# A change to a kernel

A Trainium2 kernel in raw Bass. Each change is traced through the code before it is run; then its result is given, and at the end why.

## The inputs

From the reference program:

~~~python
kernel_name = 'mk_decoder_preln_d4_seqx_r4_181b19'
~~~

The reference program's inputs, by name, type and shape:

~~~text
x: float32 [2, 512, 256]
ctx_1024: float32 [2, 1024, 256]
fside_BxSxS2_0: float32 [2, 512, 1024]
mask_BxS2_if1: int32 [2, 1024]
mask_BxSxS2_ik1: int32 [2, 512, 1024]
L0_attn_ln1_w: float32 [256]
L0_attn_ln1_b: float32 [256]
L0_attn_conv_w: float32 [256, 1, 4]
L0_attn_conv_b: float32 [256]
L0_attn_qk_w: float32 [256, 256]
L0_attn_v_w: float32 [256, 256]
L0_attn_g_w: float32 [256, 256]
L0_attn_g_b: float32 [256]
L0_attn_o_w: float32 [256, 256]
L0_attn_onorm_w: float32 [256]
L0_attn_onorm_b: float32 [256]
L0_attn_gamma_attn: float32 [16, 1, 1]
L0_attn_ln2_w: float32 [256]
L0_attn_ln2_b: float32 [256]
L0_attn_gate_w: float32 [1024, 256]
L0_attn_up_w: float32 [1024, 256]
L0_attn_down_w: float32 [256, 1024]
L0_attn_gamma1: float32 [256]
L0_attn_gamma2: float32 [256]
L0_ffn_A: float32 [6, 100, 16]
L0_ffn_B: float32 [6, 16, 256]
L0_ffn_w_gate: float32 [256, 6]
L0_ffn_wt_w: float32 [256, 256]
L0_ffn_wt_b: float32 [256]
L0_ffn_wd_w: float32 [256, 256]
L0_ffn_wd_b: float32 [256]
L0_ffn_scale: float32 [1]
L1_attn_time_mix_k: float32 [256]
L1_attn_time_mix_v: float32 [256]
L1_attn_time_mix_r: float32 [256]
L1_attn_W_k: float32 [256, 256]
L1_attn_W_v: float32 [256, 256]
L1_attn_W_r: float32 [256, 256]
L1_attn_W_o: float32 [256, 256]
L1_attn_time_decay: float32 [256]
L1_attn_time_first: float32 [256]
L1_xattn_W0: float32 [256, 256]
L1_xattn_W1: float32 [256, 256]
L1_ffn_w1: float32 [1024, 256]
L1_ffn_b1: float32 [1024]
L1_ffn_w2: float32 [256, 1024]
L1_ffn_b2: float32 [256]
L2_attn_w_qkv: float32 [3072, 256]
L2_attn_w_proj: float32 [256, 1024]
L2_attn_b_proj: float32 [256]
L2_xattn_wq_k: float32 [256, 256]
L2_xattn_wq_b: float32 [256]
L2_xattn_wk_k: float32 [256, 256]
L2_xattn_wk_b: float32 [256]
L2_xattn_wv_k: float32 [256, 256]
L2_xattn_wv_b: float32 [256]
L2_xattn_wo_k: float32 [256, 256]
L2_xattn_wo_b: float32 [256]
L2_ffn_Win: float32 [256, 64]
L2_ffn_bin_: float32 [64]
L2_ffn_W1: float32 [64, 16]
L2_ffn_b1: float32 [64, 16]
L2_ffn_W2: float32 [64, 16]
L2_ffn_b2: float32 [64]
L2_ffn_Wout: float32 [64, 256]
L2_ffn_bout: float32 [256]
L3_attn_W_attn: float32 [256, 768]
L3_attn_b_attn: float32 [768]
L3_attn_W_proj: float32 [256, 256]
L3_attn_b_proj: float32 [256]
L3_attn_temperature: float32 [1]
L3_xattn_Wq: float32 [1024, 256]
L3_xattn_bq: float32 [1024]
L3_xattn_Wk: float32 [1024, 256]
L3_xattn_bk: float32 [1024]
L3_xattn_Wv: float32 [1024, 256]
L3_xattn_bv: float32 [1024]
L3_xattn_Wo: float32 [256, 1024]
L3_xattn_bo: float32 [256]
L3_ffn_W1: float32 [1024, 256]
L3_ffn_b1: float32 [1024]
L3_ffn_W2: float32 [256, 1024]
L3_ffn_b2: float32 [256]
~~~

## The kernel

This version passes the check below. Parts that the changes do not touch are left out, as marked.

~~~python
from contextlib import ExitStack
import concourse.bass as bass
import concourse.mybir as mybir
import numpy as np
from concourse.alu_op_type import AluOpType as OP
ACT = mybir.ActivationFunctionType
AX = mybir.AxisListType
F32 = mybir.dt.float32
# ... lines 9 to 14 stand in the diff
K = 1024
DC = D // P
FF = 1024
FC = FF // P
# ... lines 19 to 22 left out
FMIN = float(np.finfo(np.float32).min)
FEPS = float(np.finfo(np.float32).eps)
ROUND = 12582912.0
FX = 4096.0
# ... lines 27 to 32 stand in the diff
          "L1_attn_time_mix_k", "L1_attn_time_mix_v", "L1_attn_time_mix_r", "L1_attn_time_decay",
          "L1_attn_time_first", "L1_ffn_b2", "L2_attn_b_proj", "L2_xattn_wo_b", "L2_ffn_bout",
          "L3_attn_b_proj", "L3_xattn_bo", "L3_ffn_b2"]
VEC1024 = ["L1_ffn_b1", "L2_ffn_b1", "L3_ffn_b1"]
# ... lines 37 to 61 left out
    def up(self):
        self.line.n += self.line.step
        return self.line.sem, self.line.step
def view(t, off, *dims):
    n = int(np.prod(dims))
    ap = t[:, off:off + n]
    if len(dims) == 1:
        return ap
    names = "abcd"[:len(dims)]
    pat = "p (" + " ".join(names) + ") -> p " + " ".join(names)
    return ap.rearrange(pat, **{k: v for k, v in zip(names[1:], dims[1:])})
def half(n):
    return slice(n * S, (n + 1) * S)
class Kernel:
    LINES = dict(pe=24, dve=36, act=30, pool=16, dma=26)
    def __init__(self, nc, ctx, aps):
        self.nc, self.a = nc, aps
        self.pe, self.dve, self.act, self.pool, self.sp = nc.tensor, nc.vector, nc.scalar, nc.gpsimd, nc.sync
        self.lines = {e: [Line(ctx.enter_context(nc.semaphore(f"{e}_{i}")), 16 if e == "dma" else 1)
                          for i in range(n)] for e, n in self.LINES.items()}
        self.turn = dict.fromkeys(self.LINES, 0)
        self.stage_end = Signal(Line(ctx.enter_context(nc.semaphore("stage_end")), 1))
        self.stages = 0
        def sb(name, cols, dt=F32):
            return ctx.enter_context(nc.sbuf_tensor(name, [P, cols], dt))
        self.X = view(sb("resid", DC * NT), 0, DC, NT)
        self.Hn = view(sb("normed", DC * NT), 0, DC, NT)
        self.ctxK = view(sb("ctx_keys", 16 * D), 0, 16, D)
# ... lines 90 to 96 stand in the diff
        self.one = sb("mean_matrix", P)
        self.ones = sb("ones_matrix", P)
        self.iden = sb("identity", P)
        self.small = sb("small", 256)
        const = sb("constants", 3)
        self.eps, self.ln15, self.e9 = (const[:, j:j + 1] for j in range(3))
        self.ps = ctx.enter_context(nc.psum_tensor("ps", [P, 4096], F32))
    def signals(self, engine, n):
        lines = self.lines[engine]
        out = []
        for _ in range(n):
            out.append(Signal(lines[self.turn[engine] % len(lines)]))
            self.turn[engine] += 1
        return out
    def slot(self, i):
        return self.ps[:, i * 1024:(i + 1) * 1024]
    def bank(self, i):
        return self.ps[:, i * S:(i + 1) * S]
    def col(self, name, c=0):
        return self.vec[:, VCOL[name] + c:VCOL[name] + c + 1]
    def fence(self):
        self.stages += 1
        for e in (self.pe, self.dve, self.act, self.pool):
            e.drain().then_inc(*self.stage_end.up())
        for e in (self.pe, self.dve, self.act, self.pool, self.sp):
            e.wait_ge(*self.stage_end(4 * self.stages))
class Norm:
    def __init__(self, k, src, dst, sq, tmp, slots, w=None, b=None, put=None):
# ... lines 125 to 127 left out
        self.squared, self.logged, self.rstd = k.signals("act", 3)
# ... lines 129 to 144 left out
    def scalar(self, act):
        tmp = self.tmp
        for n in range(B):
            act.wait_ge(*self.centred(n + 1))
            act.activation(self.sq[:, :, half(n)], self.dst[:, :, half(n)], ACT.Square).then_inc(*self.squared.up())
# ... lines 150 to 156 stand in the diff
        k, dst = self.k, self.dst
        for w in free:
            dve.wait_ge(*w)
        for n in range(B):
            dve.wait_ge(*self.mean_done(n + 1))
            for c in range(DC):
                op = dve.tensor_tensor(dst[:, c, half(n)], self.src[:, c, half(n)], self.mean[:, half(n)], OP.subtract)
            op.then_inc(*self.centred.up())
        n_scaled = 0
        for n in range(B):
            dve.wait_ge(*self.rstd(n + 1))
            for c in range(DC):
                final = dst[:, c, half(n)] if self.put is None else self.put(c, n)
                if self.w is None:
                    op = dve.tensor_tensor(final, dst[:, c, half(n)], self.tmp[:, half(n)], OP.mult)
                    continue
                dve.tensor_tensor(dst[:, c, half(n)], dst[:, c, half(n)], self.tmp[:, half(n)],
                                  OP.mult).then_inc(*self.scaled.up())
                n_scaled += 1
                dve.wait_ge(*self.scaled(n_scaled))
                op = dve.tensor_scalar(final, dst[:, c, half(n)], k.col(self.w, c), k.col(self.b, c), OP.mult, OP.add)
            op.then_inc(*self.out.up())
def group(pe, ps, wT, src, kts, m, waits=()):
    for n in range(B):
        if waits:
            pe.wait_ge(*waits[n])
        for kt in range(kts):
            mm = pe.matmul(ps[:, half(n)], wT[:, kt, m * P:(m + 1) * P], src[:, kt, half(n)],
                           start=kt == 0, stop=kt == kts - 1)
    return mm
def l0_attn(k):
    a, A, Bt, w = k.a, k.WA, k.WB, k.work
    W = {n: view(A, i * 512, 2, 256) for i, n in enumerate(("qk", "v", "g", "o"))}
    Wg, Wu, Wd = view(A, 2048, 2, FF), view(A, 4096, 2, FF), view(A, 6144, FC, D)
    cosT, blk = view(Bt, 0, 2, S), view(Bt, 1024, P)
    tmp, sq, hin = view(w, 0, NT), view(w, K, 2, NT), view(w, 3 * K, 2, NT)
# ... lines 193 to 195 left out
    kk, v, gate = view(w, 7 * K, 2, NT), view(w, 9 * K, 2, NT), view(w, 11 * K, 2, NT)
# ... lines 197 to 200 left out
    norm = [tmp, view(w, 16 * K, NT)]
    kr, out, ao, x2 = xc, v, gate, hin
    h2, hid = view(w, 5 * K, 2, NT), view(w, 7 * K, FC, NT)
    sil = [view(w, 15 * K, NT), view(w, 16 * K, NT)]
    ln1 = Norm(k, k.X, hin, sq, tmp, (0, 1))
    ln2 = Norm(k, hin, k.Hn, sq, tmp, (2, 3), "L0_attn_ln1_w", "L0_attn_ln1_b", put=lambda c, n: hpad[:, c, n, 3:])
    ln3 = Norm(k, ao, k.Hn, sq, tmp, (2, 3), "L0_attn_onorm_w", "L0_attn_onorm_b")
# ... lines 208 to 211 left out
    tap, decay, floored, khat, state, memory, x2_done, hidden, mlp, resid = k.signals("dve", 10)
# ... lines 213 to 217 left out
    def tensor(pe):
# ... lines 219 to 223 left out
        for m in range(DC):
            group(pe, k.slot(m), W["qk"], xcf, DC, m).then_inc(*qk.up())
        group(pe, k.slot(2), W["v"], xcf, DC, 0).then_inc(*v_.up())
# ... lines 227 to 232 left out
        group(pe, k.slot(1), W["v"], xcf, DC, 1).then_inc(*v_.up())
        for m in range(DC):
            pe.wait_ge(*(v_out(1), floored(1))[m])
            group(pe, k.slot(2 + m), W["g"], xcf, DC, m).then_inc(*g_.up())
        pe.wait_ge(*memory(12))
        for m in range(DC):
            group(pe, k.slot(m), W["o"], out, DC, m).then_inc(*o_.up())
# ... lines 240 to 242 left out
        for m in range(FC):
            if m >= 2:
                pe.wait_ge(*silu(m - 1))
            group(pe, k.slot((2, 0)[m % 2]), Wg, h2, DC, m).then_inc(*gated.up())
            if m >= 2:
                pe.wait_ge(*hidden(m - 1))
            group(pe, k.slot((3, 1)[m % 2]), Wu, h2, DC, m).then_inc(*upped.up())
        pe.wait_ge(*hidden(FC))
# ... lines 251 to 256 stand in the diff
            act.wait_ge(*qk(m + 1))
            act.activation(kk[:, m, :], k.slot(m), ACT.Copy)
            act.activation(sq[:, m, :], k.slot(m), ACT.Square).then_inc(*qk_out.up())
        act.wait_ge(*v_(1))
        act.activation(v[:, 0, :], k.slot(2), ACT.Copy).then_inc(*v_out.up())
        for m in range(DC):
            act.wait_ge(*floored(m + 1))
            act.activation(norm[m], norm[m], ACT.Ln, scale=2.0 ** 30).then_inc(*n_log.up())
# ... lines 265 to 281 stand in the diff
                act.wait_ge(*hidden(m - 1))
            act.activation(sil[m % 2], k.slot((2, 0)[m % 2]), ACT.Silu).then_inc(*silu.up())
    def vector(dve):
        ln1.vector(dve)
# ... lines 286 to 288 left out
        for c in range(DC):
            dve.tensor_scalar(xc[:, c], hpad[:, c, :, 0:S], k.col("cw0", c), k.col("L0_attn_conv_b", c),
                              OP.mult, OP.add).then_inc(*tap.up())
            for j in range(1, 4):
                dve.wait_ge(*tap(4 * c + j))
                dve.scalar_tensor_tensor(out=xc[:, c], in0=hpad[:, c, :, j:j + S], scalar=k.col(f"cw{j}", c),
                                         in1=xc[:, c], op0=OP.mult, op1=OP.add).then_inc(*tap.up())
        dve.memset(ones, 1.0).then_inc(*decay.up())
        for c in range(DC):
            dve.wait_ge(*decay(1 + 3 * c))
            dve.tensor_scalar(gam, ones, k.col("gamma", c), None, OP.mult).then_inc(*decay.up())
# ... lines 300 to 338 left out
        for c in range(DC):
            dve.scalar_tensor_tensor(out=x2[:, c, :], in0=k.Hn[:, c, :], scalar=k.col("L0_attn_gamma1", c),
                                     in1=x2[:, c, :], op0=OP.mult, op1=OP.add).then_inc(*x2_done.up())
        ln4.vector(dve)
        for m in range(FC):
            dve.wait_ge(*silu(m + 1))
            dve.wait_ge(*upped(m + 1))
            dve.tensor_tensor(hid[:, m, :], k.slot((3, 1)[m % 2]), sil[m % 2], OP.mult).then_inc(*hidden.up())
        for m in range(DC):
            dve.wait_ge(*downed(m + 1))
            dve.scalar_tensor_tensor(out=x2[:, m, :], in0=k.slot(2 + m), scalar=k.col("L0_attn_gamma2", m),
                                     in1=x2[:, m, :], op0=OP.mult, op1=OP.add).then_inc(*mlp.up())
            dve.wait_ge(*mlp(m + 1))
            dve.tensor_tensor(k.X[:, m, :], k.X[:, m, :], x2[:, m, :], OP.add).then_inc(*resid.up())
# ... lines 353 to 369 left out
def l0_xattn(k):
    w = k.work
    sq, tmp = view(w, 0, 2, NT), view(w, 2 * K, NT)
    hid = [view(w, (3 + 4 * b) * K, 8, S) for b in range(B)]
    ln = Norm(k, k.X, k.Hn, sq, tmp, (0, 1))
    scored, mixed = k.signals("pe", 2)
    (gelu,) = k.signals("act", 1)
    (resid,) = k.signals("dve", 1)
    def tensor(pe):
        ln.tensor(pe)
        for b in range(B):
            pe.wait_ge(*ln.out(b + 1))
            for k2 in range(4):
# ... lines 383 to 388 stand in the diff
                    for c in range(DC):
                        mm = pe.matmul(ps[:, half(j)], k.ctxT[:, c, b * S2 + kt * P:b * S2 + (kt + 1) * P],
                                       k.Hn[:, c, half(b)], start=c == 0, stop=c == 1)
                mm.then_inc(*scored.up())
        for b in range(B):
            pe.wait_ge(*gelu(4 * b + 4 if b else 6))
            ps = k.slot(2 + b)
            for m in range(DC):
                for kt in range(8):
                    mm = pe.matmul(ps[:, half(m)], k.ctxK[:, b * 8 + kt, m * P:(m + 1) * P], hid[b][:, kt, :],
# ... lines 399 to 405 stand in the diff
            act.activation(hid[b][:, 2 * k2:2 * k2 + 2, :],
                           k.slot((i + 2) % 4).rearrange("p (a s) -> p a s", a=2),
                           ACT.Gelu_apprx_tanh).then_inc(*gelu.up())
    def vector(dve):
        ln.vector(dve)
        for b in range(B):
            dve.wait_ge(*mixed(b + 1))
            dve.tensor_tensor(k.X[:, :, half(b)], k.slot(2 + b).rearrange("p (c s) -> p c s", c=2),
                              k.X[:, :, half(b)], OP.add).then_inc(*resid.up())
# ... lines 415 to 417 left out
def l0_ffn(k):
    a, w, Bt = k.a, k.work, k.WB
# ... lines 420 to 424 left out
    sq, tmp = view(w, 0, 2, NT), view(w, 2 * K, NT)
    PT = view(w, 3 * K, E_, NT)
# ... lines 427 to 429 left out
    zb, ex, gd = view(w, 12 * K, 2, NT), view(w, 14 * K, 2, NT), view(w, 16 * K, 2, NT)
    sbias = view(k.small, 192, 2)
    TILES = NT // P
    ln = Norm(k, k.X, k.Hn, sq, tmp, (0, 1))
    (loaded,) = k.signals("dma", 1)
    token, value, logit, turn, delta, down = k.signals("pe", 6)
    exped, turned, grown, logged = k.signals("act", 4)
    token_out, value_out, pick, weighed, z_done, bias_done, guard, resid = k.signals("dve", 8)
# ... lines 438 to 442 left out
    def tensor(pe):
# ... lines 444 to 462 left out
        for it in range(TILES + 1):
            if it < TILES:
# ... lines 465 to 469 left out
                for o, lo, hi in ((0, 0, 500), (S, 500, n + E_)):
                    for c in range(DC):
                        mm = pe.matmul(ps[:, o:o + hi - lo], k.Hn[:, c, it * P:(it + 1) * P], tokg[:, c, lo:hi],
# ... lines 473 to 490 left out
                                   start=e == 0, stop=e == E_ - 1)
            mm.then_inc(*delta.up())
        pe.wait_ge(*turned(TILES))
# ... lines 494 to 499 stand in the diff
                act.wait_ge(*pick(8 * it + 8))
                if it >= 2:
                    act.wait_ge(*turn(it - 1))
                ps, s = k.slot(2 + it % 2), sm[it % 2]
                for e in range(E_):
                    o = e * L_ if e < 5 else S
                    act.activation(prob[it % 2][:, e * L_:(e + 1) * L_], ps[:, o:o + L_], ACT.Exp, scale=1.0 / 16,
                                   bias=s[:, 8 + e:9 + e], accum_out=s[:, 16 + e:17 + e]).then_inc(*exped.up())
            if it:
                j = it - 1
                act.wait_ge(*turn(j + 1))
                act.activation(PT[0:L_, :, j * P:(j + 1) * P],
                               k.slot(j % 2)[0:L_, 0:E_ * P].rearrange("p (e t) -> p e t", e=E_),
                               ACT.Copy).then_inc(*turned.up())
        act.wait_ge(*bias_done(1))
        for m in range(DC):
            act.wait_ge(*down(m + 1))
            act.activation(ex[:, m, :], k.slot(m), ACT.Exp, scale=k.col("L0_ffn_scale"),
                           bias=sbias[:, m:m + 1]).then_inc(*grown.up())
            act.wait_ge(*guard(2 * m + 2))
            act.activation(ex[:, m, :], ex[:, m, :], ACT.Ln).then_inc(*logged.up())
    def vector(dve):
# ... lines 522 to 533 left out
        for it in range(TILES):
# ... lines 535 to 539 left out
            dve.tensor_reduce(mx[:, 0:5], ps[:, 0:500].rearrange("p (e l) -> p e l", e=5), AX.X,
                              OP.max).then_inc(*pick.up())
            dve.tensor_reduce(mx[:, 5:6], ps[:, S:S + L_], AX.X, OP.max).then_inc(*pick.up())
            dve.tensor_reduce(mx[:, 6:7], gl, AX.X, OP.max).then_inc(*pick.up())
# ... lines 544 to 549 left out
            dve.tensor_reduce(m2, eq, AX.X, OP.max).then_inc(*pick.up())
# ... lines 551 to 558 left out
        for h in range(B):
            dve.wait_ge(*delta(h + 1))
            dve.tensor_tensor(zb[:, :, half(h)], k.slot(2 + h).rearrange("p (c s) -> p c s", c=2), k.Hn[:, :, half(h)],
                              OP.add).then_inc(*z_done.up())
        dve.tensor_scalar(sbias, k.vec[:, VCOL["L0_ffn_wd_b"]:VCOL["L0_ffn_wd_b"] + 2], k.col("L0_ffn_scale"), None,
                          OP.mult).then_inc(*bias_done.up())
        for m in range(DC):
# ... lines 566 to 569 left out
            dve.tensor_tensor(k.X[:, m, :], k.X[:, m, :], k.Hn[:, m, :], OP.add).then_inc(*resid.up())
            dve.wait_ge(*logged(m + 1))
            dve.wait_ge(*resid(2 * m + 1))
            dve.tensor_tensor(k.X[:, m, :], k.X[:, m, :], ex[:, m, :], OP.add).then_inc(*resid.up())
# ... lines 574 to 577 left out
def l1_attn(k):
    a, w, A, Bt = k.a, k.work, k.WA, k.WB
    W = {n: view(Bt, i * 512, 2, 256) for i, n in enumerate(("k", "v", "r", "o"))}
    hp = view(Bt, 2048, 2, B, S + 1)
    sq, tmp = view(w, 0, 2, NT), view(w, 2 * K, NT)
# ... lines 583 to 585 left out
    kk, v, r = (view(w, o * K, 2, NT) for o in (7, 9, 11))
# ... lines 587 to 594 left out
    ln = Norm(k, k.X, k.Hn, sq, tmp, (0, 1), put=lambda c, n: hp[:, c, n, 1:])
    (loaded,) = k.signals("dma", 1)
    k_, v_, r_, o_ = k.signals("pe", 4)
    k_out, v_out, r_out, uk_out, prev_exp, new_exp, old_exp, cur_exp, logged, inverse = k.signals("act", 10)
    keep, mix, peak, setup, prev, top, old, total, wkv, resid = k.signals("dve", 10)
# ... lines 600 to 602 left out
    def tensor(pe):
        ln.tensor(pe)
        pe.wait_ge(*loaded(1))
        for q, (n, done, slots) in enumerate((("k", k_, (2, 3)), ("v", v_, (0, 1)), ("r", r_, (2, 3)))):
            pe.wait_ge(*mix(4 * q + 4))
            for m in range(DC):
                if n == "r":
                    pe.wait_ge(*k_out(m + 1))
                group(pe, k.slot(slots[m]), W[n], flat[n], DC, m).then_inc(*done.up())
        pe.wait_ge(*v_out(2))
        pe.wait_ge(*wkv(12))
        for m in range(DC):
# ... lines 615 to 625 stand in the diff
        for c in range(DC):
            act.wait_ge(*prev(2 * c + 2))
            act.activation(sp[:, c], sp[:, c], ACT.Exp).then_inc(*prev_exp.up())
            act.wait_ge(*new_diff(c + 1))
# ... lines 630 to 634 left out
        for c in range(DC):
            act.wait_ge(*total(2 * c + 2))
            act.activation(uk[:, c], mx[:, c], ACT.Ln, bias=k.e9).then_inc(*logged.up())
        for c in range(DC):
            act.wait_ge(*logged(c + 1))
            act.activation(uk[:, c], uk[:, c], ACT.Exp, scale=-1.0).then_inc(*inverse.up())
    def vector(dve):
# ... lines 642 to 644 left out
        for q, n in enumerate("kvr"):
            col = VCOL["L1_attn_time_mix_" + n]
            dve.tensor_scalar(om[:, 2 * q:2 * q + 2], k.vec[:, col:col + 2], -1.0, 1.0, OP.mult,
                              OP.add).then_inc(*keep.up())
            for c in range(DC):
                dve.tensor_scalar(mixed[n][:, c], hp[:, c, :, 1:], k.col("L1_attn_time_mix_" + n, c), None,
# ... lines 651 to 660 left out
        for c in range(DC):
            if c:
                dve.wait_ge(*peak(3))
            dve.tensor_scalar(wb, ones, k.col("L1_attn_time_decay", c), None, OP.mult).then_inc(*peak.up())
# ... lines 665 to 669 left out
        for c in range(DC):
            p0, p1 = pb[:, c, :, 0:S], pb[:, c, :, 1:]
            dve.scalar_tensor_tensor(out=sp[:, c], in0=p0, scalar=k.col("L1_attn_time_decay", c), in1=p1, op0=OP.add,
                                     op1=OP.subtract).then_inc(*prev.up())
# ... lines 674 to 678 left out
            dve.tensor_tensor(so[:, c], p0, mx[:, c], OP.subtract).then_inc(*old.up())
# ... lines 680 to 705 left out
        for m in range(DC):
            dve.wait_ge(*o_(m + 1))
            dve.tensor_tensor(k.X[:, m, :], k.slot(m), k.X[:, m, :], OP.add).then_inc(*resid.up())
    def gpsimd(pool):
# ... lines 710 to 712 left out
        for c in range(DC):
            pool.tensor_tensor(sn[:, c], kb[:, c], pb[:, c, :, 1:], OP.subtract).then_inc(*new_diff.up())
            pool.wait_ge(*top(c + 1))
            pool.tensor_tensor(sc[:, c], uk[:, c], mx[:, c], OP.subtract).then_inc(*cur_diff.up())
# ... lines 717 to 729 left out
class Quantizer:
# ... lines 731 to 734 left out
    def largest(self, dve, src):
        dve.tensor_reduce(self.am, src, AX.X, OP.max, apply_absolute_value=True).then_inc(*self.done.up())
# ... lines 737 to 745 left out
    def round(self, dve, dst, tmp, src):
        dve.tensor_scalar(tmp, src, self.inv, ROUND, OP.mult, OP.add).then_inc(*self.done.up())
        dve.wait_ge(*self.done(4))
        dve.tensor_scalar(dst, tmp, ROUND, None, OP.subtract).then_inc(*self.done.up())
def l1_xattn(k):
# ... lines 751 to 763 left out
    w_ffn = [A[:, j * 2048:(j + 1) * 2048] for j in range(2)]
# ... lines 765 to 767 left out
    ln = Norm(k, k.X, u, sq, tmp, (0, 1))
# ... lines 769 to 771 left out
    masked, maxed, recip, added, resid = k.signals("dve", 5)
    cols = lambda i: [sm[:, o + i % 4:o + i % 4 + 1] for o in (0, 8, 16)]
# ... lines 774 to 779 left out
    def tensor(pe):
        ln.tensor(pe)
        pe.wait_ge(*w_in(1))
        pe.wait_ge(*ln.rstd(2))
# ... lines 784 to 838 left out
    def scalar(act):
        ln.scalar(act)
        for step in range(N + 2):
            i = step
            if i < N:
                hop, b, qt = units[i]
                if qt == 0:
                    act.wait_ge(*keyed(i // 4 + 1))
                    act.activation(key[:, :, half(b)], s_psum[key_slot(i // 4)].rearrange("p (c s) -> p c s", c=2),
                                   ACT.Copy).then_inc(*key_out.up())
# ... lines 849 to 852 left out
                act.activation(prob[i % 3], prob[i % 3], ACT.Exp, scale=-1.0, bias=nm, accum_out=su).then_inc(*exped.up())
            i = step - 1
            if 0 <= i < N:
                for hf in range(2):
# ... lines 857 to 859 left out
                    act.activation(PT[i % 2][:, 4 * hf:4 * hf + 4, :].rearrange("p k t -> p (k t)"), t_psum[hf],
                                   ACT.Copy).then_inc(*turned.up())
            i = step - 2
            if i >= 0:
# ... lines 864 to 867 left out
                act.activation(out[i % 2], o_psum, ACT.Copy, scale=cols(i)[2]).then_inc(*put.up())
    def vector(dve):
        ln.vector(dve)
        dve.wait_ge(*mask_in(1))
        dve.tensor_scalar(madd, mraw, 0.0, FMIN, OP.is_equal, OP.mult).then_inc(*masked.up())
        dve.wait_ge(*masked(1))
        for step in range(N + 3):
            if step in (4, 8):
                j = step // 4 - 1
                dve.wait_ge(*ffn_in(1))
                if j:
                    dve.wait_ge(*quant[0].done(5))
                quant[j].largest(dve, w_ffn[j])
                quant[j].scale(dve)
                quant[j].round(dve, w_int[j], A[:, 6144:8192], w_ffn[j])
            i = step
            if i < N:
                b = units[i][1]
                nm, su, rs = cols(i)
                dve.wait_ge(*scored(i + 1))
                if i >= 3:
                    dve.wait_ge(*turn(2 * (i - 3) + 2))
                if i >= 4:
                    dve.wait_ge(*exped(i - 3))
                dve.tensor_tensor_reduce(prob[i % 3], s_psum[score_slot(i)], madd[:, b, :], -1.0, BIG * 3e8, OP.add,
                                         OP.min, nm).then_inc(*maxed.up())
                dve.wait_ge(*exped(i + 1))
                if i >= 4:
                    dve.wait_ge(*put(i - 3))
                dve.reciprocal(rs, su).then_inc(*recip.up())
            i = step - 3
            if i >= 0:
                hop, b, qt = units[i]
                q0 = b * S + qt * P
                dve.wait_ge(*finished(i + 1))
                dve.tensor_tensor(u[:, :, q0:q0 + P], u[:, :, q0:q0 + P], f_psum.rearrange("p (c t) -> p c t", c=2),
                                  OP.add).then_inc(*added.up())
        dve.wait_ge(*added(N))
        dve.tensor_tensor(k.X, k.X, u, OP.add).then_inc(*resid.up())
# ... lines 907 to 914 left out
def l1_ffn(k):
    w, A, Bt = k.work, k.WA, k.WB
    W1q, W2q = (view(A, 4096 + j * K, K).bitcast(BF16) for j in range(2))
    W1v = W1q.rearrange("p (c f) -> p c f", c=2)
    W2v = W2q.rearrange("p (c f) -> p c f", c=FC)
    w_scale = [view(k.small, 200 + 4 * j, 4)[:, 1:2] for j in range(2)]
    sq, tmp = view(w, 0, 2, NT), view(w, 2 * K, NT)
# ... lines 922 to 924 left out
    hid, o = view(w, 4 * K, FC, NT), view(w, 0, 2, NT)
    am8 = view(k.small, 64, FC)
    hidq = view(w, 12 * K, 4 * K).bitcast(BF16).rearrange("p (c t) -> p c t", c=FC)
    UP = (2, 3, 0, 1)
    ln = Norm(k, k.X, k.Hn, sq, tmp, (0, 1))
    in_q, hid_q = Quantizer(k, view(k.small, 8, 4)), Quantizer(k, view(k.small, 12, 4))
    up, down = k.signals("pe", 2)
    (gelu,) = k.signals("act", 1)
    bias1, largest, rounded, bias2, scaled, resid = k.signals("dve", 6)
    def tensor(pe):
        ln.tensor(pe)
        pe.wait_ge(*in_q.done(5))
        for m in range(FC):
            if m >= 4:
                pe.wait_ge(*gelu(m - 3))
            group(pe, k.slot(UP[m % 4]), W1v, hq.rearrange("p (c t) -> p c t", c=2), DC, m).then_inc(*up.up())
        pe.wait_ge(*gelu(FC))
        for kt in range(FC):
            pe.wait_ge(*rounded(2 * kt + 2))
            for m in range(DC):
                for n in range(B):
                    mm = pe.matmul(k.slot(2 + m)[:, half(n)], W2v[:, kt, m * P:(m + 1) * P], hidq[:, kt, half(n)],
                                   start=kt == 0, stop=kt == FC - 1)
# ... lines 948 to 953 stand in the diff
            act.activation(hid[:, m, :], k.slot(UP[m % 4]), ACT.Gelu, scale=ss[:, 0:1],
                           bias=b1s[:, m:m + 1]).then_inc(*gelu.up())
    def vector(dve):
        ln.vector(dve)
        dve.wait_ge(*ln.out(2))
        in_q.largest(dve, k.Hn.rearrange("p c t -> p (c t)"))
        in_q.scale(dve)
        in_q.round(dve, hq, Bt[:, 4096:6144], k.Hn.rearrange("p c t -> p (c t)"))
        dve.tensor_tensor(ss[:, 0:1], w_scale[0], in_q.s, OP.mult).then_inc(*bias1.up())
        dve.wait_ge(*bias1(1))
        col = VCOL["L1_ffn_b1"]
        dve.tensor_scalar(b1s, k.vec[:, col:col + 8], ss[:, 0:1], None, OP.mult).then_inc(*bias1.up())
        for m in range(FC):
            dve.wait_ge(*gelu(m + 1))
            dve.tensor_reduce(am8[:, m:m + 1], hid[:, m, :], AX.X, OP.max,
                              apply_absolute_value=True).then_inc(*largest.up())
        dve.wait_ge(*largest(FC))
        hid_q.largest(dve, am8)
        hid_q.scale(dve)
        for kt in range(FC):
            tmp2 = Bt[:, (kt % 2) * K:(kt % 2 + 1) * K]
            if kt >= 2:
                dve.wait_ge(*rounded(2 * kt - 2))
            dve.tensor_scalar(tmp2, hid[:, kt, :], hid_q.inv, ROUND, OP.mult, OP.add).then_inc(*rounded.up())
            dve.wait_ge(*rounded(2 * kt + 1))
            dve.tensor_scalar(hidq[:, kt, :], tmp2, ROUND, None, OP.subtract).then_inc(*rounded.up())
        dve.tensor_tensor(ss[:, 1:2], w_scale[1], hid_q.s, OP.mult).then_inc(*bias2.up())
        dve.wait_ge(*bias2(1))
        col = VCOL["L1_ffn_b2"]
        dve.tensor_scalar(b2s, k.vec[:, col:col + 2], ss[:, 1:2], None, OP.mult).then_inc(*bias2.up())
        dve.wait_ge(*bias2(2))
        dve.wait_ge(*down(1))
        for m in range(DC):
            dve.tensor_scalar(o[:, m, :], k.slot(2 + m), ss[:, 1:2], b2s[:, m:m + 1], OP.mult,
                              OP.add).then_inc(*scaled.up())
            dve.wait_ge(*scaled(m + 1))
            dve.tensor_tensor(k.X[:, m, :], k.X[:, m, :], o[:, m, :], OP.add).then_inc(*resid.up())
# ... lines 991 to 997 left out
def l2_attn(k):
    a, w = k.a, k.work
    nh, rows, nk, G = 2, 64, S // P, MHA["L2_attn"]["groups"]
    q = [view(w, s * K, NT) for s in range(2)]
    kT = [view(w, (2 + s) * K, NT) for s in range(2)]
# ... lines 1003 to 1035 left out
    ln = Norm(k, k.X, k.Hn, view(w, 15 * K, 2, NT), view(w, 17 * K, NT), (0, 1))
# ... lines 1037 to 1039 left out
    ready, part_int, truncated, inverse, whole, turned_odd, out_int, fin_step, resid = k.signals("dve", 9)
# ... lines 1041 to 1049 left out
    def tensor(pe):
# ... lines 1051 to 1053 left out
        for step in range(-6, N + 10):
# ... lines 1055 to 1091 left out
            if step in chunk_at:
# ... lines 1093 to 1097 left out
                if what == "v":
                    for j in range(4):
                        for c in range(DC):
                            k0 = n * S + j * P
                            mm = pe.matmul(p_bank[:, j * P:(j + 1) * P], k.Hn[:, c, k0:k0 + P], W[g % 2][2][:, c, :],
                                           start=c == 0, stop=c == 1)
                else:
                    for c in range(DC):
                        mm = pe.matmul(p_bank, W[g % 2][what == "k"][:, c, :], k.Hn[:, c, half(n)], start=c == 0,
# ... lines 1107 to 1110 left out
        for n in range(B):
            for m in range(DC):
                for g in range(G):
                    mm = pe.matmul(k.bank(2 * n + m), wo[:, g, m * P:(m + 1) * P], oT[:, g, half(n)], start=g == 0,
# ... lines 1115 to 1120 stand in the diff
            i = step - 3
            if 0 <= i < N:
                act.wait_ge(*clipped(i + 1))
                if i >= 4:
# ... lines 1125 to 1142 left out
            if 0 <= i < N and i % 2 == 0:
# ... lines 1144 to 1148 left out
                act.activation(PT[j % 2][:, :, :, qt * P:(qt + 1) * P],
                               t_bank[0].bitcast(I16).rearrange("p (h k t) -> p h k t", h=nh, t=P), ACT.Identity,
                               scale=1.0 / FX, bias=back).then_inc(*turned_even.up())
# ... lines 1152 to 1158 left out
        for x in range(4):
            n, m = x // 2, x % 2
            act.wait_ge(*final(x + 1))
            act.activation(fy[:, x], k.bank(x), ACT.Identity, bias=b_fx[:, m:m + 1]).then_inc(*fin.up())
            act.activation(fsign[:, x], k.bank(x), ACT.Sign, bias=b_fx[:, m:m + 1]).then_inc(*fin_sign.up())
    def vector(dve):
        dve.memset(back, -float(OFFSET) / FX).then_inc(*ready.up())
        dve.tensor_copy(iden16, k.iden[:, :]).then_inc(*ready.up())
        col = VCOL["L2_attn_b_proj"]
        dve.tensor_scalar(b_fx, k.vec[:, col:col + 2], FX, None, OP.mult).then_inc(*ready.up())
# ... lines 1169 to 1266 left out
def thin_heads(k, name):
# ... lines 1268 to 1281 left out
    bias = [view(k.WB, (1 + z) * S, S) for z in range(2)]
# ... lines 1283 to 1313 left out
    ln = Norm(k, k.X, k.Hn, view(w, 4 * K, 2, NT), view(w, 6 * K, NT), (0, 1))
# ... lines 1315 to 1317 left out
    q_plain, rest1, low, tempered, neg, values, zeroed, maxed, inverse, weighed, turned_dve, put, resid = \
# ... lines 1319 to 1331 left out
    def sync(sp):
        sp.dma_start(k.extra[:, 0:2048], a["w_" + name]).then_inc(*loaded.up())
# ... lines 1334 to 1336 left out
        if grouped:
            sp.dma_start(G, a["group"].rearrange("b (q p) k -> p b q k", p=P)).then_inc(*field.up())
# ... lines 1339 to 1341 left out
        for m in range(DC):
            for which, scr, dst in (("q", scr_q, QP), ("k", scr_k, KP)):
# ... lines 1344 to 1347 left out
                sp.wait_ge(*low(parts_of(m, which)))
# ... lines 1349 to 1357 left out
    def tensor(pe):
# ... lines 1359 to 1454 left out
        for m in range(DC):
            group(pe, k.slot(2 + m), W[3], oT, DC, m).then_inc(*final.up())
    def scalar(act):
        ln.scalar(act)
        for x, (m, which, t0) in enumerate(CHUNKS):
            z = x % 3
            if which == "k":
                act.wait_ge(*part(x + 1))
                if x >= 3:
                    act.wait_ge(*low(x - 2))
                act.activation(rest[2 * z], k.slot(x % 4)[:, 0:S], ACT.Identity,
                               bias=bqk[:, 2 + m:3 + m]).then_inc(*k_plain.up())
            act.wait_ge(*plain(x))
            act.activation((QP if which == "q" else KP)[:, 0, m, t0:t0 + S], rest[2 * z], ACT.Copy).then_inc(*hi.up())
        act.wait_ge(*zeroed(2))
        for step in range(N + 8):
            j = step // 8 if step % 8 == 6 else -1
            if step == 0 or (step % 8 == 6 and j < H - 1):
# ... lines 1473 to 1477 left out
                act.activation(vh[j % 2][:, :, 0:dh], v[:, :, j * dh:(j + 1) * dh], ACT.Copy).then_inc(*picked.up())
# ... lines 1479 to 1487 left out
            if 0 <= i < N and i % 4 == 3:
# ... lines 1489 to 1492 left out
                act.activation(partial[u % 2], o_psum[0], ACT.Copy).then_inc(*gathered.up())
            i = step - 4
            if 0 <= i < N and not on_vector(i):
                n = n_keys(i)
                for o in range(0, n, S):
# ... lines 1498 to 1502 left out
                    act.activation(PT[i // 4 % 2][:, o // P:o // P + nt, i % 4 * P:(i % 4 + 1) * P],
                                   t_psum[e % 2][:, 0:nt * P].rearrange("p (k t) -> p k t", t=P),
                                   ACT.Copy).then_inc(*turned_act.up())
        for m in range(DC):
            act.wait_ge(*finished(m + 1))
            act.activation(oT[:, m, :], k.slot(m), ACT.Copy).then_inc(*fin.up())
    def vector(dve):
        if not grouped:
            dve.reciprocal(rt, k.col("L3_attn_temperature")).then_inc(*tempered.up())
# ... lines 1512 to 1516 left out
        for x, (m, which, t0) in enumerate(CHUNKS):
# ... lines 1518 to 1520 left out
            if which == "q":
                dve.wait_ge(*part(x + 1))
                if x >= 3:
                    dve.wait_ge(*low(x - 2))
# ... lines 1525 to 1527 left out
            dve.tensor_tensor(r, y, dst[:, 0, m, t0:t0 + S], OP.subtract).then_inc(*rest1.up())
            dve.wait_ge(*middle(x + 1))
            dve.tensor_tensor(dst[:, 2, m, t0:t0 + S], r, dst[:, 1, m, t0:t0 + S], OP.subtract).then_inc(*low.up())
# ... lines 1531 to 1540 left out
        dve.wait_ge(*low(len(CHUNKS)))
# ... lines 1542 to 1590 left out
        for m in range(DC):
            dve.wait_ge(*final(m + 1))
            dve.scalar_tensor_tensor(out=k.X[:, m, :], in0=k.slot(2 + m),
                                     scalar=k.col(name + ("_wo_b" if grouped else "_b_proj"), m), in1=k.X[:, m, :],
                                     op0=OP.add, op1=OP.add).then_inc(*resid.up())
    def gpsimd(pool):
        if not grouped:
            pool.memset(k.WB[:, 2 * K:6 * K], 0.0).then_inc(*cleared.up())
# ... lines 1599 to 1610 left out
        else:
            pool.wait_ge(*field(1))
            for head in range(H):
# ... lines 1614 to 1617 left out
                pool.tensor_scalar(bias[z], rel, slope[z], 1.0, OP.mult, OP.mult).then_inc(*biased.up())
# ... lines 1619 to 1623 left out
def l2_xattn(k):
    thin_heads(k, "L2_xattn")
def l3_attn(k):
    thin_heads(k, "L3_attn")
def l2_ffn(k):
# ... lines 1629 to 1631 left out
    s, hid, g2 = view(w, 3 * K, NT), view(w, 4 * K, FC, NT), view(w, 12 * K, NT)
    ln = Norm(k, k.X, k.Hn, view(w, 0, 2, NT), view(w, 2 * K, NT), (0, 1))
    (loaded,) = k.signals("dma", 1)
    gate, up, down, out = k.signals("pe", 4)
    gate_out, relu, down_out = k.signals("act", 3)
    (resid,) = k.signals("dve", 1)
# ... lines 1638 to 1642 left out
    def tensor(pe):
# ... lines 1644 to 1658 left out
        pe.wait_ge(*relu(FC))
# ... lines 1660 to 1662 left out
        mm.then_inc(*down.up())
# ... lines 1664 to 1668 left out
    def scalar(act):
        ln.scalar(act)
        act.wait_ge(*gate(1))
        act.activation(s[0:M], k.slot(2)[0:M], ACT.Identity, bias=k.col("L2_ffn_bin_")[0:M]).then_inc(*gate_out.up())
        for m in range(FC):
            act.wait_ge(*up(m + 1))
            act.activation(hid[:, m, :], k.slot((3 + m) % 4), ACT.Relu, bias=k.col("L2_ffn_b1", m)).then_inc(*relu.up())
        act.wait_ge(*down(1))
        act.activation(g2[0:M], k.slot(3)[0:M], ACT.Identity, bias=k.col("L2_ffn_b2")[0:M]).then_inc(*down_out.up())
    def vector(dve):
        ln.vector(dve)
        for m in range(DC):
            dve.wait_ge(*out(m + 1))
            dve.scalar_tensor_tensor(out=k.X[:, m, :], in0=k.slot(m), scalar=k.col("L2_ffn_bout", m), in1=k.X[:, m, :],
                                     op0=OP.add, op1=OP.add).then_inc(*resid.up())
# ... lines 1684 to 1687 left out
class Ternary:
# ... lines 1689 to 1692 left out
    def vector(self, dve, src, dst, tmp):
        n = P * 2048
        dve.tensor_reduce(self.am, src, AX.X, OP.add, apply_absolute_value=True).then_inc(*self.done.up())
        dve.wait_ge(*self.over_all(1))
        dve.tensor_scalar(self.s, self.al, 1.0 / n, 1e-8, OP.mult, OP.max).then_inc(*self.done.up())
        dve.wait_ge(*self.done(2))
        dve.reciprocal(self.inv, self.s).then_inc(*self.done.up())
        dve.wait_ge(*self.done(3))
        dve.tensor_scalar(tmp, src, self.inv, ROUND, OP.mult, OP.add).then_inc(*self.done.up())
        dve.wait_ge(*self.done(4))
        dve.tensor_scalar(tmp, tmp, ROUND, 1.0, OP.subtract, OP.min).then_inc(*self.done.up())
        dve.wait_ge(*self.done(5))
        dve.tensor_scalar(dst, tmp, -1.0, None, OP.max).then_inc(*self.done.up())
# ... lines 1706 to 1708 left out
def l3_xattn(k):
# ... lines 1710 to 1718 left out
    w_ffn = [k.WB[:, 2560 + 2048 * j:2560 + 2048 * (j + 1)] for j in range(2)]
# ... lines 1720 to 1738 left out
    ln = Norm(k, k.X, k.Hn, view(w, 12 * K, 2, NT), view(w, 14 * K, NT), (0, 1))
    tern = [Ternary(k, view(k.small, 200 + 4 * j, 4)) for j in range(2)]
# ... lines 1741 to 1743 left out
    q_out, v_out, maxed, inverse, turned_1, resid = k.signals("dve", 6)
# ... lines 1745 to 1747 left out
    def sync(sp):
        for g in range(G):
# ... lines 1750 to 1753 left out
            if g == 1:
                sp.dma_start(causal, a["causal"]).then_inc(*consts_in.up())
                sp.dma_start(wo, a["wo_L3_xattn"]).then_inc(*consts_in.up())
                sp.dma_start(k.WB[:, 2560:6656], a["w_l3_ffn"]).then_inc(*ffn_in.up())
    def tensor(pe):
# ... lines 1759 to 1821 left out
        for m in range(DC):
            group(pe, k.slot(m), wo, oT, G, m).then_inc(*final.up())
    def scalar(act):
        ln.scalar(act)
        for step in range(-6, N + 8):
            i = step - 8
            if 0 <= i < N and i % nk == nk - 1:
                j = i // nk
                act.wait_ge(*pv(j + 1))
                act.activation(oT[:, j // B, half(j % B)], o_bank, ACT.Copy).then_inc(*gathered.up())
            i = step - 1
            if 0 <= i < N:
                n = n_keys(i)
                for h in range(nh):
# ... lines 1836 to 1838 left out
                    act.activation(prob[i % NP][:, h, 0:n], prob[i % NP][:, h, 0:n], ACT.Exp, scale=-1.0,
                                   bias=minmax[i % 4][:, h:h + 1],
                                   accum_out=sums[i % 4][:, h:h + 1]).then_inc(*exped.up())
            if step - 1 in chunk_at:
                x = chunk_at[step - 1]
                g, what, n, _ = CHUNKS[x]
                if what == "k":
# ... lines 1846 to 1848 left out
                    act.activation(kT[g % 2][:, half(n)], p_bank, ACT.Identity,
                                   bias=weights[g % 2][:, 897:898]).then_inc(*k_out.up())
            i = step - 3
            if 0 <= i < N:
# ... lines 1853 to 1856 left out
                act.activation(PT[j % 2][:, 0, 0:nt, qt * P:(qt + 1) * P],
                               t_bank[0][:, 0:nt * P].rearrange("p (k t) -> p k t", t=P),
                               ACT.Copy).then_inc(*turned_0.up())
    def vector(dve):
        ln.vector(dve)
        for step in range(-6, N + 4):
# ... lines 1863 to 1872 left out
                    dve.tensor_tensor_reduce(prob[i % NP][:, h, 0:n], s_bank[i % 2][:, h, 0:n], causal[:, S - n:S], -1.0,
                                             BIG * 3e8, OP.add, OP.min, minmax[i % 4][:, h:h + 1]).then_inc(*maxed.up())
            if step in (6, 14):
                j = int(step == 14)
# ... lines 1877 to 1883 stand in the diff
                if i >= 4:
                    dve.wait_ge(*weighed(2 * i - 6))
                dve.reciprocal(recip[i % 4], sums[i % 4]).then_inc(*inverse.up())
            if step - 1 in chunk_at:
# ... lines 1888 to 1911 left out
        for m in range(DC):
            dve.wait_ge(*final(m + 1))
            dve.scalar_tensor_tensor(out=k.X[:, m, :], in0=k.slot(m), scalar=k.col("L3_xattn_bo", m),
                                     in1=k.X[:, m, :], op0=OP.add, op1=OP.add).then_inc(*resid.up())
    def gpsimd(pool):
        for step in range(N + 2):
            if step in (6, 14):
                tern[int(step == 14)].gpsimd(pool)
# ... lines 1920 to 1926 left out
    sync(k.sp)
    tensor(k.pe)
    scalar(k.act)
    vector(k.dve)
# ... lines 1931 to 1969 stand in the diff
        x_in, ctx_in = k.signals("dma", 2)
        (consts,) = k.signals("dve", 1)
        k.sp.dma_start(k.vec[:, :], a["vecs"]).then_inc(*x_in.up())
        k.sp.dma_start(k.iden[:, :], a["ident"]).then_inc(*x_in.up())
        k.sp.dma_start(k.X, a["xT"].rearrange("(c p) t -> p c t", p=P)).then_inc(*x_in.up())
# ... lines 1975 to 1981 left out
            e.wait_ge(*x_in(3))
            e.wait_ge(*consts(5))
        for s in stages:
# ... lines 1985 to 1992 stand in the diff
def kxm(w):
    k, m = w.shape
    return np.ascontiguousarray(w.reshape(k // P, P, m).transpose(1, 0, 2))
# ... lines 1996 to 2000 left out
def lay_out(i):
    f = np.float32
    o = {}
    o["xT"] = np.ascontiguousarray(i["x"].reshape(NT, D).T)
# ... lines 2005 to 2042 left out
    o["group"] = np.ascontiguousarray(i["fside_BxSxS2_0"])
# ... lines 2044 to 2093 left out
~~~

## The check

Each version is built for the chip and then run in the instruction-level simulator with its race detector on. The run must end, and the outputs must be finite and agree with the reference within bounds. A version can fail by a data race, a semaphore race, a deadlock, NaN or inf, wrong values, a read of memory that it has not written, or a refusal by the build. The simulator fills memory that was never written with NaN and refuses most reads of bytes that still belong to an earlier tile.

## Change 1, to the kernel above

~~~diff
--- before.py
+++ after.py
@@ -9,6 +9,7 @@
 BF16 = mybir.dt.bfloat16
 I32 = mybir.dt.int32
 I16 = mybir.dt.int16
+F32R = mybir.dt.float32r
 B, S, D, S2 = 2, 512, 256, 1024
 NT = B * S
 P = 128
@@ -27,6 +28,7 @@
 FXMAX = 8 * FX - 1
 HALF = 0.49998
 OFFSET = 256
+LN_EXP = "natural_log_exp_and_others"
 VEC256 = ["L0_attn_ln1_w", "L0_attn_ln1_b", "L0_attn_conv_b", "L0_attn_g_b", "L0_attn_onorm_w",
           "L0_attn_onorm_b", "L0_attn_ln2_w", "L0_attn_ln2_b", "L0_attn_gamma1", "L0_attn_gamma2",
           "cw0", "cw1", "cw2", "cw3", "gamma", "L0_ffn_wd_b",
@@ -90,7 +92,6 @@
         self.ctxT = view(sb("ctx_feat", DC * B * S2), 0, DC, B * S2)
         self.WA = sb("arena_a", 8192)
         self.WB = sb("arena_b", 8192)
-        self.work = sb("work", 19 * 1024)
         self.wst = [sb("head_weights", 3 * DC * P + P + 8), sb("head_weights_2", 3 * DC * P + P + 8)]
         self.extra = sb("extra", 2048)
         self.vec = sb("vecs", NVEC)
@@ -150,7 +151,6 @@
         for n in range(B):
             act.wait_ge(*self.var_done(n + 1))
             act.activation(tmp[:, half(n)], self.var[:, half(n)], ACT.Ln, bias=self.k.eps).then_inc(*self.logged.up())
-        for n in range(B):
             act.wait_ge(*self.logged(n + 1))
             act.activation(tmp[:, half(n)], tmp[:, half(n)], ACT.Exp, scale=-0.5).then_inc(*self.rstd.up())
     def vector(self, dve, free=()):
@@ -251,6 +251,7 @@
         for m in range(DC):
             group(pe, k.slot(2 + m), Wd, hid, FC, m).then_inc(*downed.up())
     def scalar(act):
+        act.preload_act_table_set(LN_EXP)
         ln1.scalar(act)
         ln2.scalar(act)
         for m in range(DC):
@@ -265,17 +266,20 @@
         for m in range(DC):
             act.wait_ge(*n_log(m + 1))
             act.activation(norm[m], norm[m], ACT.Exp, scale=-0.5, bias=k.ln15).then_inc(*n_inv.up())
+        act.preload_act_table(ACT.Sigmoid)
         act.wait_ge(*v_(2))
         act.activation(v[:, 1, :], k.slot(1), ACT.Copy).then_inc(*v_out.up())
         for m in range(DC):
             act.wait_ge(*g_(m + 1))
             act.activation(gate[:, m, :], k.slot(2 + m), ACT.Sigmoid,
                            bias=k.col("L0_attn_g_b", m)).then_inc(*g_out.up())
+        act.preload_act_table_set(LN_EXP)
         for m in range(DC):
             act.wait_ge(*o_(m + 1))
             act.activation(ao[:, m, :], k.slot(m), ACT.Copy).then_inc(*o_out.up())
         ln3.scalar(act)
         ln4.scalar(act)
+        act.preload_act_table(ACT.Silu)
         for m in range(FC):
             act.wait_ge(*gated(m + 1))
             if m >= 2:
@@ -383,6 +387,8 @@
                 i = 4 * b + k2
                 if i >= 4:
                     pe.wait_ge(*gelu(i - 3))
+                if i == 3:
+                    pe.wait_ge(*ln.logged(2))
                 ps = k.slot((i + 2) % 4)
                 for j in range(2):
                     kt = 2 * k2 + j
@@ -399,7 +405,9 @@
                                    start=kt == 0, stop=kt == 7)
             mm.then_inc(*mixed.up())
     def scalar(act):
+        act.preload_act_table_set(LN_EXP)
         ln.scalar(act)
+        act.preload_act_table(ACT.Gelu_apprx_tanh)
         for i in range(8):
             act.wait_ge(*scored(i + 1))
             b, k2 = divmod(i, 4)
@@ -494,6 +502,7 @@
         for m in range(DC):
             group(pe, k.slot(m), WD, zb, DC, m, [z_done(1), z_done(2)]).then_inc(*down.up())
     def scalar(act):
+        act.preload_act_table_set(LN_EXP)
         ln.scalar(act)
         for it in range(TILES + 1):
             if it < TILES:
@@ -615,11 +624,13 @@
             group(pe, k.slot(m), W["o"], so.rearrange("p c b s -> p c (b s)"), DC, m).then_inc(*o_.up())
     def scalar(act):
         ln.scalar(act)
+        act.preload_act_table(ACT.Sigmoid)
         for dst, func, done, out, slots in ((kk, ACT.Copy, k_, k_out, (2, 3)), (v, ACT.Copy, v_, v_out, (0, 1)),
                                             (r, ACT.Sigmoid, r_, r_out, (2, 3))):
             for m in range(DC):
                 act.wait_ge(*done(m + 1))
                 act.activation(dst[:, m, :], k.slot(slots[m]), func).then_inc(*out.up())
+        act.preload_act_table_set(LN_EXP)
         act.wait_ge(*k_out(2))
         for c in range(DC):
             act.activation(uk[:, c], kb[:, c], ACT.Identity, bias=k.col("L1_attn_time_first", c)).then_inc(*uk_out.up())
@@ -948,6 +959,7 @@
         mm.then_inc(*down.up())
     def scalar(act):
         ln.scalar(act)
+        act.preload_act_table(ACT.Gelu)
         act.wait_ge(*bias1(2))
         for m in range(FC):
             act.wait_ge(*up(m + 1))
@@ -1115,6 +1127,7 @@
                                    stop=g == G - 1)
                 mm.then_inc(*final.up())
     def scalar(act):
+        act.preload_act_table_set(LN_EXP)
         ln.scalar(act)
         act.wait_ge(*ready(3))
         for step in range(-6, N + 12):
@@ -1877,7 +1890,7 @@
                 if j:
                     dve.wait_ge(*tern[0].done(6))
                 dve.wait_ge(*ffn_in(1))
-                tern[j].vector(dve, w_ffn[j], w_ffn[j], k.extra[:, 0:2048])
+                tern[j].vector(dve, w_ffn[j], k.tern[:, 2048 * j:2048 * (j + 1)], k.extra[:, 0:2048])
             i = step - 2
             if 0 <= i < N:
                 dve.wait_ge(*exped(2 * i + 2))
@@ -1931,39 +1944,77 @@
     gpsimd(k.pool)
 def l3_ffn(k):
     w = k.work
-    W1 = k.WB[:, 2560:4608].rearrange("p (c f) -> p c f", c=2)
-    W2 = k.WB[:, 4608:6656].rearrange("p (c f) -> p c f", c=FC)
-    hid = view(w, 4 * K, FC, NT)
+    W1 = k.tern[:, 0:2048].rearrange("p (c f) -> p c f", c=2)
+    W2 = k.tern[:, 2048:4096].rearrange("p (c f) -> p c f", c=FC)
+    parts = k.scope.enter_context(k.nc.sbuf_tensor("parts", [P, 10 * K], F32R))
+    xhi, xlo = view(parts, 0, 2, NT), view(parts, 2 * K, 2, NT)
+    hid = [view(k.WA, j * K, NT) for j in range(3)]
+    hhi = [view(parts, (4 + j) * K, NT) for j in range(3)]
+    hlo = [view(parts, (7 + j) * K, NT) for j in range(3)]
     ln = Norm(k, k.X, k.Hn, view(w, 0, 2, NT), view(w, 2 * K, NT), (0, 1))
     up, down = k.signals("pe", 2)
-    (gelu,) = k.signals("act", 1)
-    (resid,) = k.signals("dve", 1)
+    x_high, gelu = k.signals("act", 2)
+    x_low, high, low, resid = k.signals("dve", 4)
     def tensor(pe):
         ln.tensor(pe)
-        for m in range(FC):
-            if m >= 4:
-                pe.wait_ge(*gelu(m - 3))
-            elif m >= 2:
-                pe.wait_ge(*ln.out(2))
-            group(pe, k.slot((m + 2) % 4), W1, k.Hn, DC, m, () if m else [ln.out(1), ln.out(2)]).then_inc(*up.up())
-        pe.wait_ge(*gelu(FC))
-        for m in range(DC):
-            group(pe, k.slot(2 + m), W2, hid, FC, m).then_inc(*down.up())
+        pe.wait_ge(*ln.rstd(2))
+        for m in range(FC + 2):
+            if m < FC:
+                if m >= 2:
+                    pe.wait_ge(*gelu(m - 1))
+                for n in range(B):
+                    if m == 0:
+                        pe.wait_ge(*x_high(n + 1))
+                    for x in (xhi, xlo):
+                        if m == 0 and x is xlo:
+                            pe.wait_ge(*x_low(n + 1))
+                        for c in range(DC):
+                            mm = pe.matmul(k.slot(2 + m % 2)[:, half(n)], W1[:, c, m * P:(m + 1) * P], x[:, c, half(n)],
+                                           start=x is xhi and c == 0, stop=x is xlo and c == 1)
+                mm.then_inc(*up.up())
+            j = m - 2
+            if j >= 0:
+                pe.wait_ge(*low(j + 1))
+                for n in range(B):
+                    for d in range(DC):
+                        for x in (hhi, hlo):
+                            mm = pe.matmul(k.slot(n)[:, half(d)], W2[:, j, d * P:(d + 1) * P], x[j % 3][:, half(n)],
+                                           start=j == 0 and x is hhi, stop=j == FC - 1 and x is hlo)
+                    if j == FC - 1:
+                        mm.then_inc(*down.up())
     def scalar(act):
         ln.scalar(act)
+        act.preload_act_table(ACT.Gelu)
+        for n in range(B):
+            act.wait_ge(*ln.out(n + 1))
+            act.activation(xhi[:, :, half(n)], k.Hn[:, :, half(n)], ACT.Copy).then_inc(*x_high.up())
         for m in range(FC):
             act.wait_ge(*up(m + 1))
-            act.activation(hid[:, m, :], k.slot((m + 2) % 4), ACT.Gelu, bias=k.col("L3_ffn_b1", m)).then_inc(*gelu.up())
+            if m >= 3:
+                act.wait_ge(*low(m - 2))
+            act.activation(hid[m % 3], k.slot(2 + m % 2), ACT.Gelu, bias=k.col("L3_ffn_b1", m)).then_inc(*gelu.up())
     def vector(dve):
         ln.vector(dve)
-        for m in range(DC):
-            dve.wait_ge(*down(m + 1))
-            dve.scalar_tensor_tensor(out=k.X[:, m, :], in0=k.slot(2 + m), scalar=k.col("L3_ffn_b2", m), in1=k.X[:, m, :],
-                                     op0=OP.add, op1=OP.add).then_inc(*resid.up())
+        for n in range(B):
+            dve.wait_ge(*x_high(n + 1))
+            dve.tensor_tensor(xlo[:, :, half(n)], k.Hn[:, :, half(n)], xhi[:, :, half(n)].bitcast(F32),
+                              OP.subtract).then_inc(*x_low.up())
+        for m in range(FC):
+            dve.wait_ge(*gelu(m + 1))
+            dve.tensor_copy(hhi[m % 3], hid[m % 3]).then_inc(*high.up())
+            dve.wait_ge(*high(m + 1))
+            dve.tensor_tensor(hlo[m % 3], hid[m % 3], hhi[m % 3].bitcast(F32), OP.subtract).then_inc(*low.up())
+        for n in range(B):
+            dve.wait_ge(*down(n + 1))
+            for d in range(DC):
+                dve.scalar_tensor_tensor(out=k.X[:, d, half(n)], in0=k.slot(n)[:, half(d)], scalar=k.col("L3_ffn_b2", d),
+                                         in1=k.X[:, d, half(n)], op0=OP.add, op1=OP.add).then_inc(*resid.up())
     tensor(k.pe)
     scalar(k.act)
     vector(k.dve)
-STAGES = [l0_attn, l0_xattn, l0_ffn, l1_attn, l1_xattn, l1_ffn, l2_attn, l2_xattn, l2_ffn, l3_attn, l3_xattn, l3_ffn]
+W19, W15, W3 = 19 * K, 15 * K, 3 * K
+STAGES = [(l0_attn, W19), (l0_xattn, W19), (l0_ffn, W19), (l1_attn, W19), (l1_xattn, W19), (l1_ffn, W19), (l2_attn, W19),
+          (l2_xattn, W19), (l2_ffn, W19), (l3_attn, W19), (l3_xattn, W15), (l3_ffn, W3)]
 def decoder(nc, a, stages):
     with ExitStack() as ctx:
         k = Kernel(nc, ctx, a)
@@ -1985,8 +2036,14 @@
             if s:
                 for e in (k.pe, k.dve, k.act, k.pool):
                     e.wait_ge(*ctx_in(2))
-            STAGES[s](k)
-            k.fence()
+            with ExitStack() as scope:
+                stage, cols = STAGES[s]
+                if stage is l3_xattn:
+                    k.tern = ctx.enter_context(nc.sbuf_tensor("ternary_weights", [P, 4096], F32R))
+                k.scope = scope
+                k.work = scope.enter_context(nc.sbuf_tensor(f"work_{s}", [P, cols], F32))
+                stage(k)
+                k.fence()
         (stored,) = k.signals("dma", 1)
         k.sp.dma_start(a["out"].rearrange("(c p) t -> p c t", p=P), k.X).then_inc(*stored.up())
         k.sp.wait_ge(*stored(1))
~~~

### Trace

1. Hunks in order.
 - Constants: `F32R` and `LN_EXP` are added, and the permanent `work` tensor (19*1024 columns) goes.
 - `Norm.scalar`: the second `for n` is dropped, so Ln(0), Exp(0), Ln(1), Exp(1) replaces Ln, Ln, Exp, Exp (`logged`, `rstd`, `tmp`, var slot).
 - `l0_attn`, `l0_xattn`, `l0_ffn`, `l1_attn`, `l1_ffn`, `l2_attn`: activation table preloads.
 - `l0_xattn` PE: a wait `ln.logged(2)` at i == 3.
 - `l3_xattn`: the ternary result goes to `k.tern`, not in place in `k.WB`.
 - `l3_ffn`: rewritten with hi/lo F32R parts; slots 0 to 3, `k.WA`, `parts`, new signals.
 - `STAGES` and `decoder`: per-stage `work_{s}`; `ternary_weights` is allocated at `l3_xattn`.

2. Space: the previous total sits near the limit, so it is summed in columns. X 2048, Hn 2048, ctxK 4096, ctxT 4096, WA and WB 16384, wst 2*904 = 1808, extra 2048, three matrices 384, small 256, constants 3: 33171. `NVEC` is not printed. Its printed VEC names give 28*2 + 3*8 = 80, plus a few more. Work was 19456. Now: stages of W19 take 19456; `l3_xattn` takes 4096 + 15*1024 = 19456; `l3_ffn` takes 4096 + 3072 + 10240 = 17408. The peak is exactly the old peak, which fitted; in bytes 52627*4 = 210508 plus vecs, unchanged by this version.

3. Context nesting: `k.tern` enters `ctx` before `work_10` enters `scope`. `scope` closes work first and `tern` survives into `l3_ffn`; there `parts` enters after `work_11` and leaves before it. Allocation stays last-in first-out. `k.fence()` is inside the scope, so all four compute engines have drained before the bytes are reused.

4. Do the views fit the smaller work? In `l3_xattn` the printed Norm views end at 14*K + NT = 15K, exactly W15. Its other views are left out. In `l3_ffn`, sq is 0 to 2K and tmp 2K to 3K: exactly W3.

5. Norm merge. For n = 0: `var_done(1)`, Ln, `logged(1)`, Exp, `rstd(1)`; then the same for n = 1. Ln(1) touches the other half of `tmp`, so DVE's read of half 0 after `rstd(1)` is safe. Does anything rely on `rstd(1)` or `out(1)` implying Ln(1) had read the var bank? Formerly it did; now `logged(2)` or `rstd(2)` does.

6. `l0_xattn`: i = 0..3 use slots 2, 3, 0, 1 after `ln.out(1)`. i = 2 takes slot 0 (mean): `out(1)` comes after both centring passes on DVE, so those reads are over. i = 3 takes slot 1 (var), both halves: Ln(1) might still be reading bank 3. The added `pe.wait_ge(*ln.logged(2))` at i == 3 closes it. `logged(2)` depends on the var matmuls already issued, so no cycle arises.

7. Other stages for the same hazard. `l0_attn`: taps read `hpad[:, c, :, ...]`, both batches, so out(2) must be met; ln2 uses slots 2, 3 while ln1 holds 0, 1. `l1_attn`: mixes read `hp[:, c, :, 1:]`, both batches. `l1_xattn` prints `ln.rstd(2)`. `l1_ffn` waits `in_q.done(5)`, after `ln.out(2)`. `thin_heads` chunks use `k.slot(x % 4)[:, 0:S]`, never the upper bank of slot 1, which is the one Ln(1) reads. `l2_ffn` writes slots 0 and 1 for up products of `s`, which ACT makes after `ln.scalar` on its FIFO queue. For `l0_ffn`, transposes follow `exped`, likewise later on ACT; value lines there, and the chunk waits of `l2_attn` and `l3_xattn`, are left out.

8. Preloads: the Trainium skill's ScalarE page states that `natural_log_exp_and_others` holds both exp and ln, and that cheap functions such as Copy are in every set. In `l0_attn` Sigmoid is preloaded, then LN_EXP returns before ln3, then Silu before the gated loop. That page says a missing function gives silent garbage unless a load precedes the activation, and that the back end puts a load before each one needing it. A preload touches no data buffer or signal. The builder bodies are not printed.

9. Ternary weights: `Ternary.vector` writes `tmp` in `k.extra`, and the last `tensor_scalar(dst, tmp, -1.0, None, OP.max)` writes `k.tern[:, 2048*j : 2048*(j+1)]` for j = 0, 1. `done(6)` guards the shared tmp. `l3_ffn` reads 0:2048 as W1 and 2048:4096 as W2, the same order as WB 2560 and 4608 before. The fence orders write and read. Values are -1, 0, 1, exact in any float format, and DVE writes SBUF legally.

10. `l3_ffn` operands: `parts` is F32R of 10K: xhi 0–2K, xlo 2K–4K, hhi 4K–7K, hlo 7K–10K. All fit. Both matmul operands are F32R and the output is F32 PSUM. xhi is written by ACT in F32R, xlo, hhi and hlo by DVE in F32R: every matmul input is produced under that dtype. DVE reads hi parts through a same-width `bitcast(F32)`.

11. Start: PE waits `rstd(2)`, then `x_high(1)` for half 0, then `x_low(1)`. DVE's xlo waits `x_high(n+1)`, which ACT gives after `ln.out(n+1)`; thus Hn is complete by a semaphore, not just DVE order. Each up bank starts at xhi, c = 0 and stops at xlo, c = 1: four matmuls in one bank of 512 fp32. Groups for n = 0 and n = 1 sit in different banks.

12. Ring of three. m = 2: PE waits `gelu(1)` before reusing slot 2, runs up, then j = 0 after `low(1)`. m = 3: DVE rewrites hhi[0] after `gelu(4)`, hence after `up(4)`. That increment sits on PE's m = 3 up group, behind j = 0 at m = 2. The TensorE page of the Trainium skill states MATMULs complete in program order, so j = 0 is done. hlo[0] follows the same chain. m = 4: hhi[1] needs j = 1, issued at m = 3, ahead of `up(5)`. ACT rewrites hid[0] at m = 3 after `low(1)`, so both DVE reads are over. m = 7 repeats this with index 1: `low(5)` frees hid[1], and j = 4 at m = 6 precedes `up(8)`.

13. Could it lock? PE's j = 0 waits `low(1)` from `gelu(1)` from `up(1)`, already issued at m = 0. At m = 3 ACT needs `up(4)` and `low(1)`, neither behind it. Tail trips m = 8 and 9 wait `low(7)` and `low(8)` only. No cycle.

14. Down accumulation: `k.slot(n)[:, half(d)]` gives four separate banks, opened at j = 0 with hhi, closed at j = 7 with hlo. Interleaved up groups use slots 2 and 3, so no start clears them. Slots 0 and 1 held mean and var, both read out before `low(1)`. `down(1)` comes after both d of n = 0; DVE then reads slot 0 while PE writes slot 1, distinct banks. Output index X[:, d, half(n)] matches output block d, batch n.

15. Signals: `l3_ffn` takes two ACT and four DVE signals beyond Norm's, far below 30 and 36 lines, so no two share a semaphore in the stage. Values: ternary weights are exact and x is carried as hi plus rounded remainder, so precision loss is small.

16. No fault follows from the printed lines. The riskiest new access is slot 1 at i == 3 in `l0_xattn`, closed by `ln.logged(2)`; next is the hhi ring, closed by `up(m+1)` behind the earlier down group. Residual risk lies in unprinted early-slot waits of other stages and the preload calls. The forecast is a pass.

Verdict before the run: it passes the check (chance of passing: 80 in 100).

### Result

The version passed the check.

## Why change 1 passed

A near version failed with a data race:

~~~text
PsumBankConflict: PSUM bank conflict (core 0): PE WRITE(ps) and the earlier Activation READ(ps) both use PSUM bank 3, partitions 0-31, and nothing orders them: the earlier instruction is Activation instruction #51 and engine PE is only synchronized with Activation instructions through #50.
Prior Instruction I-675 : ACT Activation wait:S[pe_17]>=2 out=[dt.float32@work_1_set+2560:[[19456, 128], [1, 512]]] in=[dt.float32@ps_set+1536:[[4096, 128], [1, 512]], dt.float32@constants_set:[[3, 128], [1, 1]], 1, 0] func=ActivationFunctionType.Ln  update:S[act_20]++1
[cut]
~~~

From that version to this one:

~~~diff
--- before.py
+++ after.py
@@ -388,4 +388,6 @@
                 if i >= 4:
                     pe.wait_ge(*gelu(i - 3))
+                if i == 3:
+                    pe.wait_ge(*ln.logged(2))
                 ps = k.slot((i + 2) % 4)
                 for j in range(2):
~~~

The weakest place is `l0_xattn`, where PE takes over the Norm's PSUM. Slots are 1024 columns, so slot 1 is banks 2 and 3; the second variance half lies in bank 3. At `i == 3`, `k.slot((i + 2) % 4)` is slot 1, while PE has only waited `ln.out(1)`.

In the earlier kernel both Ln instructions stood ahead of the first Exp on ACT, so `rstd(1)`, and through DVE `out(1)`, came behind the bank-3 read. Removing the second `for n in range(B):` gives Ln, Exp, Ln, Exp: `out(1)` now covers the first Exp only.

The near version lacks `pe.wait_ge(*ln.logged(2))`. Its message names Activation #51, an Ln reading `ps_set+1536` (bank 3), writing `work_1_set+2560` (second half of `tmp`) with `constants_set` as bias; PE is synchronized through #50, by the code the first Exp. The PE instruction is cut, so the `half(1)` matmuls at `i == 3` are the likely writers. The added wait orders exactly that Ln before them, and it cannot lock, since the variance matmuls are issued earlier by `ln.tensor(pe)`.

The deciding rule is the message's: same bank, same partitions, nothing ordering them. The Trainium skill's PSUM page calls such an overlap a hardware error; a chip was not run.

The trace in hindsight. The forecast was right. Steps 5 and 6 decided it: they found that `out(1)` no longer covers the second Ln, and named bank 3 and `ln.logged(2)`, as the near version's message confirms. The space sum of 52627 columns, the ring of three and the tail waits `low(7)` and `low(8)` recount correctly. Step 7 rested partly on left-out PE lines in `l0_attn`, `l0_ffn`, `l2_attn`, `l2_ffn`, `thin_heads` and `l3_xattn`, and step 8 on unprinted preload bodies; step 4 left most `l3_xattn` views open. The pass settles these for the simulator only.

To carry over. When two loops on one engine are merged so that a signal comes earlier, list every later reuse of a PSUM bank that relied on that signal to cover a read now issued after it, and check that each has its own wait.
